# A change to a kernel

A Trainium2 kernel in raw Bass. Each change is traced through the code before it is run; then its result is given, and at the end why.

## The inputs

From the reference program:

~~~python
kernel_name = 'mk_conv_seq_d2_conv_nchw512_r2_9a7dbc'
~~~

The reference program's inputs, by name, type and shape:

~~~text
x: float32 [8, 256, 32, 32]
L0_conv_gamma: float32 [1, 256, 1, 1]
L0_conv_w_qkv: float32 [768, 256]
L0_conv_w_out: float32 [256, 256]
L0_conv_cpb_w0: float32 [64, 2]
L0_conv_cpb_b0: float32 [64]
L0_conv_cpb_w1: float32 [64, 64]
L0_conv_cpb_b1: float32 [64]
L0_conv_cpb_w2: float32 [8, 64]
L0_conv_cpb_b2: float32 [8]
L1_conv_Wf: float32 [32, 256]
L1_conv_bf: float32 [32]
L1_conv_Wg: float32 [32, 256]
L1_conv_bg: float32 [32]
L1_conv_Wh: float32 [256, 256]
L1_conv_bh: float32 [256]
L1_conv_gamma: float32 [1]
~~~

## The kernel

This version passes the check below. Parts that the changes do not touch are left out, as marked.

~~~python
from contextlib import ExitStack
import numpy as np
import concourse.bass as bass
from concourse import mybir
ALU = mybir.AluOpType
ACT = mybir.ActivationFunctionType
AX_X = mybir.AxisListType.X
F32 = mybir.dt.float32
F32R = mybir.dt.float32r
P = 128
HD = 32
HG = P // HD
# ... lines 13 to 16 left out
HP = HG // 2
P_SLOTS = 5
PV_LAG = 2
def two_layer_attention(nc, x, gamma, w_qkv, w_out, w0, b0, w1, b1, w2, b2,
                        Wf, bf, Wg, bg, Wh, bh, gamma1, rel_log, ident_in, out):
    B, C, H, W = x.shape
    N = H * W
    KC = C // P
    NT = N // P
    HALF = 512
    NHALF = N // HALF
    G = C // P
    ROWS = P // W
    DY, DX = 2 * H - 1, 2 * W - 1
# ... lines 31 to 34 left out
    KS = 3 * HD
    TG = NHALF * NT
    x_dram = x.rearrange("b (k p) h w -> b p k (h w)", p=P)
    out_dram = out.rearrange("b (k p) h w -> b p k (h w)", p=P)
    table_dram = nc.dram_tensor("bias_table", [G * HG, DY * DX], F32)
    q_dram = nc.dram_tensor("q_parts", [2, HG, HD, N], F32)
    k_dram = nc.dram_tensor("k_parts", [2, HG, HD, N], F32)
    lines_dram = nc.dram_tensor("bias_lines", [W, G * HG, DY, W], F32)
    with ExitStack() as ctx:
        def sb(name, shape, dt=F32):
            return ctx.enter_context(nc.sbuf_tensor(name, shape, dt))
        def sem(name):
            return ctx.enter_context(nc.semaphore(name))
        psum = ctx.enter_context(nc.psum_tensor("psum", [P, 8, HALF], F32))
        def pair(bank):
            return psum[:, bank:bank + 2, :].rearrange("p a b -> p (a b)")
        ident = sb("ident", [P, P])
        mean_w = sb("mean_w", [P, P])
        eps_col = sb("eps_col", [P, 1])
        wqkvT = sb("wqkvT", [P, KC, 3 * C])
        woutT = sb("woutT", [P, G, C])
        whT = sb("whT", [P, KC, C])
        wfgT = sb("wfgT", [P, KC, 2, KS])
        bfg = sb("bfg", [KS, 2])
        bh_all = sb("bh_all", [P, C])
        gamma_col = sb("gamma_col", [P, KC])
        gamma1_col = sb("gamma1_col", [P, 1])
        bias_lines = sb("bias_lines_sb", [P, G * HG, NA * W])
        xn = sb("xn", [P, KC, N])
        st = sb("st", [P, 2, N], F32R)
        q_stack = sb("q_stack", [KS + 2, G, HG, N], F32R)
        k_stack = sb("k_stack", [KS + 2, HG, N], F32R)
        vT = sb("vT", [P, NT, C])
# ... lines 68 to 75 left out
        biased = sb("biased", [P, BIASED, N])
        probs = sb("probs", [P, P_SLOTS, 2, HALF])
        o = sb("o", [P, G, N])
        x1 = sb("x1", [P, KC, N])
        fg_stack = sb("fg_stack", [KS, 2, N], F32R)
        nmax1 = sb("nmax1", [P, NT])
        l1 = sb("l1", [P, NT])
        rl1 = sb("rl1", [P, NT])
# ... lines 84 to 90 stand in the diff
        wq_raw = wraw[:, 0:6 * C].rearrange("p (t c) -> p t c", c=C)
        wo_raw = wraw[:, 6 * C:8 * C].rearrange("p (t c) -> p t c", c=C)
        wh_raw = wraw[:, 8 * C:10 * C].rearrange("p (t c) -> p t c", c=C)
        wf_raw = wraw[0:C8, 10 * C:11 * C]
        wg_raw = wraw[0:C8, 11 * C:12 * C]
        mlp = wraw[0:D0, 12 * C:]
        w0T, w1_raw, w1T = mlp[0:2, 0:D0], mlp[:, D0:2 * D0], mlp[:, 2 * D0:3 * D0]
        w2T, w2_raw = mlp[:, 3 * D0:3 * D0 + G * HG], mlp[0:G * HG, 4 * D0:5 * D0]
        b0_col, b1_col = mlp[:, 5 * D0:5 * D0 + 1], mlp[:, 5 * D0 + 1:5 * D0 + 2]
        b2_col = mlp[0:G * HG, 5 * D0 + 2:5 * D0 + 3]
# ... lines 101 to 104 left out
        assert MC * MSTEPS == DY * DX and MC <= HALF
        rel_sb = room[0:2, 0:DY * DX]
        table_sb = room[0:G * HG, DY * DX:2 * DY * DX]
# ... lines 108 to 124 left out
        x_loaded = counted("x_loaded", 16)
# ... lines 126 to 128 left out
        q_stored = counted("q_stored", G * 16)
        q_loaded = counted("q_loaded", G * Q_DMAS)
        k_stored = counted("k_stored", G * 16)
        k_loaded = counted("k_loaded", G * K_DMAS)
        rows_loaded = counted("rows_loaded", G * 32)
        y_stored = counted("y_stored", 16)
        TENSOR = dict(mean_mm=1, var_mm=1, qk_mm=2 * G, v_mm=NT, a_mm=G * HG * NT, shift_mm=G, s_mm=G * TG * HP,
                      pv_mm=G * TG, proj_mm=KC * NHALF, fg_mm=2, h_mm=NT, s1_mm=NT, sa_mm=NT)
        VECTOR = dict(centered=KC, normed=KC, lo_ready=2 * G, a_max=G * HG * NT, scaled=G, shifted=2 * G, split_hi=G,
                      parts_ready=G, bias_added=G * TG * HP, x1_ready=KC * NHALF, fg_lo=2, h_ready=NT,
                      nmax1_ready=NT, rl1_ready=NT, hs_ready=NT, y_ready=KC * NHALF)
        SCALAR = dict(squared=KC, rstd_ready=2, hi_ready=2 * G, v_ready=NT, sum_ready=G * HG * NT, ln_ready=2 * G,
                      rows_ready=G, probs_ready=G * TG * HP, o_ready=G * NHALF, fg_hi=2, e1_ready=NT)
        for kind in (TENSOR, VECTOR, SCALAR):
            for name, n in kind.items():
                counted(name, n)
        lines_loaded = sem("lines_loaded")
        per_batch = {name: k for name, (s, k) in credit.items()}
        SEMS = {name: s for name, (s, k) in credit.items()}
        def need(eng, name, b, n):
            value = b * per_batch[name] + (per_batch[name] + n)
            if isinstance(value, int):
                if value > 0:
                    eng.wait_ge(SEMS[name], value)
            elif eng is nc.sync:
                need_beside(eng, (lines_stored, 16 * W), (name, b, n))
            else:
                eng.wait_ge(SEMS[name], value)
        def need_beside(eng, constant, *waits):
            values = [(name, b * per_batch[name] + (per_batch[name] + n)) for name, b, n in waits]
            values = [(name, v if isinstance(v, int) else eng.to_reg(v)) for name, v in values]
            eng.wait_ge(*constant)
            for name, v in values:
# ... lines 162 to 186 stand in the diff
                if kind in LAYER_1:
                    if not first:
                        yield kind, arg, b - 1
                elif kind in AHEAD or (kind in QK and g == 1):
                    if not last:
                        yield kind, arg, b + 1
                else:
# ... lines 194 to 218 stand in the diff
                    if kind in kinds:
                        yield kind, arg, B - 1
        def batches(eng, body):
            body(0, first=True, last=False)
            with eng.Fori(1, B - 1) as b:
                body(b, first=False, last=False)
            body(B - 1, first=False, last=True)
        SN = TG * HP
        KCHUNKS = (0, 3 * NT // 4 * P, N)
        block = ctx.enter_context(nc.Block())
        @block.sync
        def _(sp):
            for name in ("x_loaded", "res_loaded", "q_stored", "q_loaded", "k_stored", "k_loaded", "rows_loaded",
                         "y_stored"):
                sp.sem_inc(SEMS[name], per_batch[name])
            sp.dma_start(xn[:], x_dram[0]).then_inc(x_loaded, 16)
            n = 0
            for dst, src in (
# ... lines 237 to 241 left out
                (bh_all[:], bh.rearrange("(a c) -> a c", a=1).broadcast_to((P, C))),
# ... lines 243 to 249 left out
            ):
                sp.dma_start(dst, src).then_inc(weights_loaded, 16)
                n += 1
            for part in range(KS // HD):
                sp.dma_start(bfg[part * HD:(part + 1) * HD, 0:1],
                             bf.rearrange("(a b) -> a b", b=1)).then_inc(weights_loaded, 16)
                sp.dma_start(bfg[part * HD:(part + 1) * HD, 1:2],
# ... lines 257 to 263 left out
            for x in range(W):
                src = table_dram.ap().rearrange("h (a w) -> h a w", w=DX)[:, :, W - 1 - x:2 * W - 1 - x]
                sp.dma_start(lines_dram.ap()[x], src).then_inc(lines_stored, 16)
# ... lines 267 to 271 left out
            def through_dram(dram, store_sem):
                sp.dma_start(dram.ap().rearrange("l h d n -> (h d) l n"), st[:].bitcast(F32)).then_inc(store_sem, 16)
            def q_rows(b, g, stacks_done):
                need(sp, "lo_ready", b, 2 * g + 1)
# ... lines 276 to 282 left out
            def k_out(b, g):
                need(sp, "lo_ready", b, 2 * g + 2)
                need(sp, "k_loaded", b, g * K_DMAS)
                through_dram(k_dram, k_stored)
            def k_in(b, g, chunk):
                need(sp, "k_stored", b, 16 * (g + 1))
                cols = slice(KCHUNKS[chunk], KCHUNKS[chunk + 1])
                for r, part in enumerate((0, 1, 0)):
                    sp.dma_start(k_stack[r * HD:(r + 1) * HD, :, cols].bitcast(F32),
                                 k_dram.ap()[part, :, :, cols].rearrange("h d n -> d h n")).then_inc(k_loaded, 16)
            def shift_to_stack(b, g):
                need(sp, "rows_ready", b, g + 1)
                for part in range(2):
                    sp.dma_start(q_stack[KS + part:KS + part + 1, g].bitcast(F32)
# ... lines 297 to 299 left out
            def residual_in(b):
                need(sp, "y_stored", b, 0)
                sp.dma_start(x1[:], x_dram[b]).then_inc(res_loaded, 16)
            def result_out(b):
                need(sp, "y_ready", b, KC * NHALF)
                sp.dma_start(out_dram[b], x1[:]).then_inc(y_stored, 16)
            q_rows(0, 0, ("s_mm", -1, SN))
            k_out(0, 0)
# ... lines 308 to 321 stand in the diff
                    k_in(b, 1, chunk)
                if not last:
                    q_rows(b + 1, 0, ("s_mm", b, SN))
                    k_out(b + 1, 0)
# ... lines 326 to 337 stand in the diff
        def _(pe):
            for name in TENSOR:
                pe.sem_inc(SEMS[name], per_batch[name])
            pe.wait_ge(weights_loaded, 16 * N_WEIGHTS)
            pe.wait_ge(consts_set, 1)
            turned = 0
            for src in tiles_to_turn((wq_raw, wo_raw, wh_raw), (wf_raw, wg_raw), (w0_raw, w1_raw, w2_raw)):
                rows, cols = src.shape
                if turned >= 8:
                    pe.wait_ge(w_kept, turned - 7)
                pe.transpose(psum[0:cols, turned % 8, 0:rows], src, ident[0:rows, 0:rows]).then_inc(w_turned, 1)
# ... lines 349 to 351 left out
            for m in range(MSTEPS):
                if m:
                    pe.wait_ge(mlp_act, 2 * m)
                pe.matmul(psum[0:D0, 0, 0:MC], w0T, rel_sb[:, m * MC:(m + 1) * MC], start=True,
                          stop=True).then_inc(mlp_mm, 1)
                pe.wait_ge(mlp_act, 2 * m + 1)
                pe.matmul(psum[0:D0, 1, 0:MC], w1T, h_a, start=True, stop=True).then_inc(mlp_mm, 1)
                pe.wait_ge(mlp_act, 2 * m + 2)
                if m:
# ... lines 361 to 431 stand in the diff
                    mm.then_inc(SEMS["h_mm"], 1)
                elif kind == "s1":
                    if arg == 0:
                        need(pe, "fg_lo", b, 2)
                    bank = slot_free(("s1", arg), b + 1, g, first, tail)
                    for half in range(NHALF):
                        mm = pe.matmul(psum[:, bank + half, :], fg_stack[:, 0, arg * P:(arg + 1) * P],
# ... lines 439 to 457 stand in the diff
                    if item[1] < 2:
                        need(pe, "bias_added", B - 1, G * SN)
                    else:
                        need(pe, "e1_ready", B - 1, item[1] - 1)
                    return 2 * (item[1] % 2)
                prior = before_in_slot(g, first, item)
                if prior is None:
                    need(pe, "bias_added", b, g * SN)
                elif prior[0] == "a":
                    need(pe, "a_max", b, g * A_TILES + prior[1] + 1)
                else:
                    need(pe, "e1_ready", b - 1, prior[1] + 1)
                return bank_of(g, first, item)
            def rows_phase(b, g, first, last):
                need(pe, "q_loaded", b, (g + 1) * Q_DMAS)
                need(pe, "k_loaded", b, (g + 1) * K_DMAS)
                for m in range(A_TILES):
                    h, t = divmod(m, NT)
                    bank = slot_free(("a", m), b, g, first)
                    for half in range(NHALF):
                        mm = pe.matmul(psum[:, bank + half, :], q_stack[0:KS, g, h, t * P:(t + 1) * P],
                                       back(k_stack[0:KS, h, :], half * HALF, HALF, N), start=True, stop=True)
                    mm.then_inc(SEMS["a_mm"], 1)
                    for kind, arg, e in side_work(g, b, m, first, last):
                        do(kind, arg, e, g, first, last)
                for kind, arg, e in side_work(g, b, TAIL, first, last):
                    do(kind, arg, e, g, first, last)
# ... lines 485 to 487 left out
                pe.matmul(psum[0:2 * HG * NT, 0, 0:P], shift_parts[:].rearrange("p l m -> p (l m)"), ident[:],
                          start=True, stop=True).then_inc(SEMS["shift_mm"], 1)
            def columns_phase(b, g, first, last):
                for q in range(TG + PV_LAG):
                    if q < TG:
                        t, half = divmod(q, NHALF)
                        for j in range(HP):
                            n = q * HP + j
# ... lines 496 to 503 stand in the diff
                                mm = pe.matmul(psum[:, PAIR_BANKS[n % S_SLOTS] + i, :],
                                               k_stack[:, 2 * j + i, t * P:(t + 1) * P],
                                               back(q_stack[:, g, 2 * j + i, :], half * HALF, HALF, N),
                                               start=True, stop=True)
                            mm.then_inc(SEMS["s_mm"], 1)
# ... lines 509 to 519 stand in the diff
                            mm = pe.matmul(psum[h * HD:(h + 1) * HD, 4 + half, :],
                                           vT[:, t, (g * HG + h) * HD:(g * HG + h + 1) * HD],
# ... lines 522 to 534 stand in the diff
                do(kind, arg, b, 1, False, False, tail=True)
        @block.scalar
        def _(act):
# ... lines 538 to 544 stand in the diff
                        need(act, "centered", b, k + 1)
                        nc.scalar.activation(squares[:, k, :], xn[:, k, :], ACT.Square).then_inc(SEMS["squared"], 1)
                elif kind == "rstd":
                    need(act, "var_mm", b, 1)
                    need(act, "proj_mm", b - 2, KC * NHALF)
# ... lines 550 to 586 stand in the diff
                        need(act, "a_max", b, g * A_TILES + m + 1)
                        nc.scalar.activation(biased[:, m % BIASED, :], biased[:, m % BIASED, :], ACT.Exp, scale=-1.0,
# ... lines 589 to 595 stand in the diff
                    need(act, "ln_ready", b, 2 * g + 1)
                    nc.scalar.activation(invsum[:], lnsum[:], ACT.Exp, scale=-1.0).then_inc(SEMS["ln_ready"], 1)
# ... lines 598 to 603 stand in the diff
                            need(act, "pv_mm", b, g * TG + (n - P_SLOTS) // HP + 1)
                        elif n == 0:
                            need(act, "pv_mm", b, g * TG)
                            need(act, "sa_mm", b - 2 + g, NT)
                        nc.scalar.activation(probs[:, n % P_SLOTS], biased[:, n % BIASED, :]
                                             .rearrange("p (i n) -> p i n", i=2),
                                             ACT.Exp).then_inc(SEMS["probs_ready"], 1)
                    if g == 0:
                        need(act, "proj_mm", b - 1, KC * NHALF)
                    elif not last:
                        need(act, "normed", b + 1, KC)
                    for half in range(NHALF):
                        need(act, "pv_mm", b, g * TG + TG - NHALF + half + 1)
                        nc.scalar.copy(o[:, g, half * HALF:(half + 1) * HALF],
# ... lines 618 to 624 stand in the diff
                dve.sem_inc(SEMS[name], per_batch[name])
            nc.vector.memset(mean_w[:], 1.0 / C)
            nc.vector.memset(k_stack[KS:KS + 2].bitcast(F32), 1.0)
            nc.vector.memset(eps_col[:], EPS).then_inc(consts_set, 1)
            dve.wait_ge(weights_loaded, 16 * N_WEIGHTS)
            turned = 0
            def turned_in(rows, cols):
                nonlocal turned
                turned += 1
                dve.wait_ge(w_turned, turned)
                return psum[0:cols, (turned - 1) % 8, 0:rows]
            for t in range(3 * KC):
                for k in range(KC):
                    nc.vector.tensor_scalar(wqkvT[:, k, t * P:(t + 1) * P], turned_in(P, P), gamma_col[:, k:k + 1],
                                            None, ALU.mult).then_inc(w_kept, 1)
            for dst in (woutT, whT):
# ... lines 641 to 643 left out
            for t in range(2):
                for k in range(KC):
                    src = turned_in(C8, P)
                    for part in range(KS // HD):
                        last = nc.vector.tensor_copy(wfgT[:, k, t, part * HD:(part + 1) * HD], src)
                    last.then_inc(w_kept, 1)
            nc.vector.tensor_copy(w0T, turned_in(D0, 2)).then_inc(w_kept, 1)
            nc.vector.tensor_copy(w1T, turned_in(D0, D0)).then_inc(w_kept, 1)
            nc.vector.tensor_copy(w2T, turned_in(G * HG, D0)).then_inc(w_kept, 1)
            added = 0
            for m in range(MSTEPS):
                for layer, (bank, col, dst) in enumerate(((0, b0_col, h_a), (1, b1_col, h_b))):
                    dve.wait_ge(mlp_mm, 3 * m + layer + 1)
                    nc.vector.tensor_scalar(h_sum, psum[0:D0, bank, 0:MC], col, None,
# ... lines 658 to 663 left out
                nc.vector.tensor_scalar(table_sb[:, m * MC:(m + 1) * MC], psum[0:G * HG, 2, 0:MC], b2_col, None, ALU.add).then_inc(table_ready, 1)
            def do(kind, arg, b, g, first, tail=False):
                if kind == "centre":
                    need(dve, "mean_mm", b, 1)
                    for k in range(KC):
                        nc.vector.tensor_tensor(xn[:, k, :], xn[:, k, :], pair(4),
                                                ALU.subtract).then_inc(SEMS["centered"], 1)
                elif kind == "norm":
                    need(dve, "rstd_ready", b, 2)
# ... lines 673 to 685 stand in the diff
                    cols = slice(half * HALF, (half + 1) * HALF)
# ... lines 687 to 700 stand in the diff
                    if arg == 0:
                        need(dve, "pv_mm", b + 1, 0 if tail else TG)
                    need(dve, "h_mm", b, arg + 1)
                    nc.vector.tensor_tensor(hT[:, arg, :], psum[:, 4 + arg % 2, 0:C], bh_all[:],
                                            ALU.add).then_inc(SEMS["h_ready"], 1)
                elif kind == "max1":
                    bank = 2 * (arg % 2) if tail else bank_of(g, first, ("s1", arg))
                    need(dve, "s1_mm", b, arg + 1)
                    nc.vector.tensor_reduce(nmax1[:, arg:arg + 1], pair(bank), AX_X, ALU.max,
                                            negate=True).then_inc(SEMS["nmax1_ready"], 1)
                elif kind == "scale_h":
                    need(dve, "e1_ready", b, arg + 1)
                    nc.vector.reciprocal(rl1[:, arg:arg + 1], l1[:, arg:arg + 1]).then_inc(SEMS["rl1_ready"], 1)
                    need(dve, "rl1_ready", b, arg + 1)
                    need(dve, "h_ready", b, NT)
                    if arg >= 2:
                        need(dve, "sa_mm", b, arg - 1)
                    nc.vector.tensor_scalar(hs[:, arg % 2, :], hT[:, arg, :], rl1[:, arg:arg + 1], None,
                                            ALU.mult).then_inc(SEMS["hs_ready"], 1)
                elif kind == "add_y":
                    need(dve, "sa_mm", b, NT)
                    for c in range(KC):
                        for half in range(NHALF):
                            cols = slice(half * HALF, (half + 1) * HALF)
# ... lines 725 to 731 stand in the diff
                    for m in range(A_TILES):
                        h, t = divmod(m, NT)
                        a0 = (H - ROWS - ROWS * t) * W
                        free = (("sum_ready", b, g * A_TILES + m - BIASED + 1) if m >= BIASED else
                                ("probs_ready", b, g * SN))
                        need_beside(dve, (lines_loaded, 16 * ROWS), ("a_mm", b, g * A_TILES + m + 1), free)
                        nc.vector.tensor_tensor_reduce(biased[:, m % BIASED, :], pair(bank_of(g, first, ("a", m))),
                                                       bias_lines[:, g * HG + h, a0:a0 + N], -1.0, BIG, ALU.add,
                                                       ALU.min, nmax[:, m:m + 1]).then_inc(SEMS["a_max"], 1)
                        for kind, arg, e in side_work(g, b, m, first, last):
                            do(kind, arg, e, g, first)
                    need(dve, "a_max", b, (g + 1) * A_TILES)
# ... lines 744 to 758 left out
                    for kind, arg, e in side_work(g, b, TAIL, first, last):
                        do(kind, arg, e, g, first)
                    for n in range(SN):
                        q, j = divmod(n, HP)
                        t, half = divmod(q, NHALF)
                        a0 = (half * (H // NHALF) - ROWS * t + H - ROWS) * W
                        need(dve, "s_mm", b, g * SN + n + 1)
                        if n >= BIASED:
                            need(dve, "probs_ready", b, g * SN + n - BIASED + 1)
                        elif n == 0:
                            need(dve, "sum_ready", b, (g + 1) * A_TILES)
                        bank = PAIR_BANKS[n % S_SLOTS]
                        nc.vector.tensor_tensor(biased[:, n % BIASED, :].rearrange("p (i n) -> p i n", i=2),
                                                psum[:, bank:bank + 2, :],
                                                bias_lines[:, g * HG + 2 * j:g * HG + 2 * j + 2, a0:a0 + HALF],
                                                ALU.add).then_inc(SEMS["bias_added"], 1)
            batches(dve, element)
            for kind, arg, b in alone(LAYER_1):
                do(kind, arg, b, 1, False, tail=True)
N_WEIGHTS = 16 + 6
def back(ap, start, count, total):
    first = total - 1 - start
    stop = first - count
    return ap[:, first:(stop if stop >= 0 else None):-1]
def tiles_to_turn(square, narrow, small):
    for raw in square:
# ... lines 785 to 800 left out
def kernel(**inputs):
# ... lines 802 to 807 left out
    for name, a in named:
        arrays[f"in_{name}_dram"] = a
        args.append(nc.dram_tensor(f"in_{name}_dram", a.shape, mybir.dt.from_np(a.dtype), kind="ExternalInput").ap())
    for i, (shape, dtype) in enumerate(_OUTS):
        args.append(nc.dram_tensor(f"out_{i}_dram", shape, mybir.dt.from_np(np.dtype(dtype)),
# ... lines 813 to 816 left out
~~~

## The check

Each version is built for the chip and then run in the instruction-level simulator with its race detector on. The run must end, and the outputs must be finite and agree with the reference within bounds. A version can fail by a data race, a semaphore race, a deadlock, NaN or inf, wrong values, a read of memory that it has not written, or a refusal by the build. The simulator fills memory that was never written with NaN and refuses most reads of bytes that still belong to an earlier tile.

## Change 1, to the kernel above

~~~diff
--- before.py
+++ after.py
@@ -84,7 +84,7 @@
         squares = st[:].bitcast(F32)
         lnvar = o[:, 1, :]
         rstd = o[:, 1, :]
-        attn1 = probs[:, 0:2].rearrange("p s h n -> p s (h n)")
+        attn1 = (probs[:, 0].rearrange("p h n -> p (h n)"), probs[:, 1].rearrange("p h n -> p (h n)"), o[:, 1, :])
         hT = probs[:, 2:4].rearrange("p s h n -> p (s h n)").rearrange("p (t c) -> p t c", c=C)
         hs = probs[:, 4, 0].rearrange("p (s c) -> p s c", c=C)
         wraw = probs[:].rearrange("p s h n -> p (s h n)")
@@ -162,25 +162,29 @@
                 eng.wait_ge(SEMS[name], v)
         A_TILES = HG * NT
         TAIL = A_TILES
-        side_0 = [(t, "v", t) for t in range(NT)]
-        side_0 += [(8, "q", 0), (9, "q", 1), (10, "split_q", 0), (11, "k", 0), (12, "k", 1), (15, "split_k", 0)]
-        side_0 += [(16 + j, "proj", j) for j in range(KC * NHALF)]
-        side_0 += [(17 + j, "add_x", j) for j in range(KC * NHALF)]
-        side_0 += [(21, "f", 0), (22, "f", 1), (23, "split_f", 0), (25, "g", 0), (26, "g", 1), (27, "split_g", 0)]
-        side_1 = [(0, "mean", 0), (1, "centre", 0), (2, "square", 0), (3, "var", 0), (4, "rstd", 0), (5, "norm", 0)]
-        side_1 += [(6, "q", 0), (7, "q", 1), (8, "split_q", 0), (8, "k", 0), (9, "k", 1), (12, "split_k", 0)]
-        side_1 += [(12 + t // 2, "h", t) for t in range(NT)]
-        side_1 += [(12 + (t + 1) // 2, "keep_h", t) for t in range(NT)]
-        THREE = 16
+        QUANTA = 4
+        side_0 = [(i, "q", i) for i in range(QUANTA)] + [(3, "high_q", 0), (5, "low_q", 0)]
+        side_0 += [(4 + i, "k", i) for i in range(QUANTA)] + [(9, "high_k", 0), (11, "low_k", 0)]
+        side_0 += [(8 + t, "v", t) for t in range(NT)] + [(7 + t, "keep_v", t) for t in range(NT)]
+        side_0 += [(14 + i, "proj", i) for i in range(KC * NHALF * G)]
+        side_0 += [(15 + 2 * j, "add_x", j) for j in range(KC * NHALF)]
+        side_0 += [(20 + i, "mean", i) for i in range(QUANTA)] + [(23, "centre", 0), (24, "square", 0)]
+        side_0 += [(24 + i, "f", i) for i in range(QUANTA)] + [(27, "high_f", 0), (29, "low_f", 0)]
+        side_0 += [(28 + i, "var", i) for i in range(QUANTA)] + [(31, "rstd", 0), (TAIL, "norm", 0)]
+        side_0 += [(TAIL, "g", i) for i in range(QUANTA)] + [(TAIL, "high_g", 0), (TAIL, "low_g", 0)]
+        side_1 = [(i, "q", i) for i in range(QUANTA)] + [(3, "high_q", 0), (5, "low_q", 0)]
+        side_1 += [(4 + i, "k", i) for i in range(QUANTA)] + [(9, "high_k", 0), (11, "low_k", 0)]
+        side_1 += [(8 + t, "h", t) for t in range(NT)] + [(8 + t, "keep_h", t) for t in range(NT)]
         for t in range(NT):
-            side_1 += [(16 + 2 * t, "s1", t), (16 + 2 * t, "max1", t), (17 + 2 * t, "scale_h", t),
-                       (18 + 2 * t, "sa", 2 * t), (19 + 2 * t if t + 1 < NT else TAIL, "sa", 2 * t + 1)]
+            side_1 += [(12 + 2 * t, "s1", t), (12 + 2 * t, "max1", t), (12 + 2 * t, "exp1", t),
+                       (14 + 2 * t, "scale_h", t)]
+            side_1 += [(16 + 2 * t + i // 2, "sa", QUANTA * t + i) for i in range(QUANTA)]
         side_1 += [(TAIL, "add_y", 0)]
-        LAYER_1 = ("proj", "add_x", "f", "split_f", "g", "split_g", "h", "keep_h", "s1", "max1", "scale_h", "sa",
-                   "add_y")
+        LAYER_1 = ("proj", "add_x", "f", "high_f", "low_f", "g", "high_g", "low_g", "h", "keep_h", "s1", "max1",
+                   "exp1", "scale_h", "sa", "add_y")
         AHEAD = ("mean", "centre", "square", "var", "rstd", "norm")
-        QK = ("q", "k", "split_q", "split_k")
-        def side_work(g, b, m, first, last, at_once=False):
+        QK = ("q", "high_q", "low_q", "k", "high_k", "low_k")
+        def side_work(g, b, m, first, last):
             for at, kind, arg in (side_0, side_1)[g]:
                 if at != m:
                     continue
@@ -194,25 +198,21 @@
                     yield kind, arg, b
         PAIR_BANKS = (0, 2, 6)
         S_SLOTS = len(PAIR_BANKS)
+        PAIR_BANKS = (0, 2, 6)
+        S_SLOTS = len(PAIR_BANKS)
         def ring(g, first):
-            items, slots = [], []
+            items = []
             for m in range(A_TILES):
-                count = S_SLOTS if g == 0 or first or m < THREE else S_SLOTS - 1
-                now = [("a", m)]
+                items.append(("a", m))
                 if g == 1 and not first:
-                    now += [("s1", arg) for at, kind, arg in side_1 if at == m and kind == "s1"]
-                for item in now:
-                    items.append(item)
-                    slots.append((slots[-1] + 1) % count if slots else 0)
-            return items, slots
+                    items += [("s1", arg) for at, kind, arg in side_1 if at == m and kind == "s1"]
+            return items
         def bank_of(g, first, item):
-            items, slots = ring(g, first)
-            return PAIR_BANKS[slots[items.index(item)]]
+            return PAIR_BANKS[ring(g, first).index(item) % 2]
         def before_in_slot(g, first, item):
-            items, slots = ring(g, first)
+            items = ring(g, first)
             n = items.index(item)
-            before = [i for i in range(n) if slots[i] == slots[n]]
-            return items[before[-1]] if before else None
+            return items[n - 2] if n >= 2 else None
         def alone(kinds):
             for schedule in (side_0, side_1):
                 for at, kind, arg in sorted(schedule, key=lambda entry: entry[0]):
@@ -308,14 +308,12 @@
             k_in(0, 0, 0)
             k_in(0, 0, 1)
             def element(b, first, last):
-                if not first:
-                    residual_in(b - 1)
                 q_rows(b, 1, ("s_mm", b, 0))
+                k_out(b, 1)
                 if not last:
                     need(sp, "v_mm", b, NT)
                     need(sp, "qk_mm", b, 2 * G)
                     sp.dma_start(xn[:], x_dram[b + 1]).then_inc(x_loaded, 16)
-                k_out(b, 1)
                 shift_to_stack(b, 0)
                 for chunk in range(2):
                     need(sp, "s_mm", b, KCHUNKS[chunk + 1] // P * NHALF * HP)
@@ -326,12 +324,12 @@
                 shift_to_stack(b, 1)
                 if not first:
                     result_out(b - 1)
+                residual_in(b)
                 if not last:
                     for chunk in range(2):
                         need(sp, "s_mm", b, SN + KCHUNKS[chunk + 1] // P * NHALF * HP)
                         k_in(b + 1, 0, chunk)
             batches(sp, element)
-            residual_in(B - 1)
             result_out(B - 1)
             sp.wait_ge(y_stored, 16 * (B + 1))
         @block.tensor
@@ -361,71 +359,68 @@
                     pe.wait_ge(table_ready, m)
                 pe.matmul(psum[0:G * HG, 2, 0:MC], w2T, h_b, start=True, stop=True).then_inc(mlp_mm, 1)
             pe.wait_ge(table_ready, MSTEPS)
-            def halves(b, stage, arg, first_bank, lhsT, rhs, done):
-                for k in range(KC):
-                    mm = pe.matmul(psum[:, first_bank + arg, :] if stage != "fg" else psum[0:KS, first_bank + arg, :],
-                                   lhsT(k), rhs(k), start=(k == 0), stop=(k == KC - 1))
-                if done:
+            def product(quantum, bank, lhsT, src, done, rows=P):
+                half, k = divmod(quantum, KC)
+                mm = pe.matmul(psum[0:rows, bank + half, :], lhsT(k), src[:, k, half * HALF:(half + 1) * HALF],
+                               start=(k == 0), stop=(k == KC - 1))
+                if quantum == NHALF * KC - 1:
                     mm.then_inc(SEMS[done], 1)
-            def tokens(src, arg):
-                return lambda k: src[:, k, arg * HALF:(arg + 1) * HALF]
             def do(kind, arg, b, g, first, last, tail=False):
                 if kind == "mean":
-                    need(pe, "x_loaded", b, 16)
-                    need(pe, "o_ready", b - 1, NHALF)
-                    for half in range(NHALF):
-                        halves(b, kind, half, 4, lambda k: mean_w[:], tokens(xn, half), None if half == 0 else "mean_mm")
+                    if arg == 0:
+                        need(pe, "x_loaded", b, 16)
+                        need(pe, "v_ready", b - 1, NT)
+                    product(arg, 4, lambda k: mean_w[:], xn, "mean_mm")
                 elif kind == "var":
-                    need(pe, "squared", b, KC)
-                    for half in range(NHALF):
-                        halves(b, kind, half, 4, lambda k: mean_w[:], tokens(squares, half),
-                               None if half == 0 else "var_mm")
-                elif kind == "q":
-                    need(pe, "normed", b, KC)
-                    if g == 0:
-                        need(pe, "v_ready", b, NT)
+                    if arg == 0:
+                        need(pe, "squared", b, KC)
+                    product(arg, 4, lambda k: mean_w[:], squares, "var_mm")
+                elif kind in ("q", "k"):
                     ng = 1 - g
-                    halves(b, kind, arg, 4, lambda k: wqkvT[:, k, ng * P:(ng + 1) * P], tokens(xn, arg),
-                           "qk_mm" if arg else None)
-                elif kind == "k":
-                    ng = 1 - g
-                    need(pe, "lo_ready", b, 2 * ng + 1)
-                    halves(b, kind, arg, 4, lambda k: wqkvT[:, k, C + ng * P:C + (ng + 1) * P], tokens(xn, arg),
-                           "qk_mm" if arg else None)
+                    t = ("q", "k").index(kind)
+                    if arg == 0:
+                        need(pe, "normed", b, KC)
+                        name, full = (("o_ready", G * NHALF), ("bias_added", G * SN))[t]
+                        need(pe, name, b - 1, full if ng else full // 2)
+                    product(arg, 4 + 2 * t, lambda k: wqkvT[:, k, t * C + ng * P:t * C + (ng + 1) * P], xn, "qk_mm")
                 elif kind == "v":
-                    if arg < 2:
-                        need(pe, "o_ready", b, 0)
-                    else:
+                    if arg == 0:
+                        need(pe, "lo_ready", b, 3)
+                    elif arg >= 2:
                         need(pe, "v_ready", b, arg - 1)
                     for k in range(KC):
                         mm = pe.matmul(psum[:, 4 + arg % 2, 0:C], xn[:, k, arg * P:(arg + 1) * P],
                                        wqkvT[:, k, 2 * C:3 * C], start=(k == 0), stop=(k == KC - 1))
                     mm.then_inc(SEMS["v_mm"], 1)
                 elif kind == "proj":
+                    j, gg = divmod(arg, G)
+                    c, half = divmod(j, NHALF)
                     if arg == 0:
                         need(pe, "o_ready", b, G * NHALF)
-                        if not tail:
+                        if tail:
+                            need(pe, "bias_added", b, G * SN)
+                        else:
                             need(pe, "lo_ready", b + 1, 4)
-                    elif arg >= 2:
-                        need(pe, "x1_ready", b, arg - 1)
-                    c, half = divmod(arg, NHALF)
-                    halves(b, kind, arg % 2, 4, lambda gg: woutT[:, gg, c * P:(c + 1) * P], tokens(o, half), "proj_mm")
+                    elif j >= 2 and gg == 0:
+                        need(pe, "x1_ready", b, j - 1)
+                    mm = pe.matmul(psum[:, 6 + j % 2, :], woutT[:, gg, c * P:(c + 1) * P],
+                                   o[:, gg, half * HALF:(half + 1) * HALF], start=(gg == 0), stop=(gg == G - 1))
+                    if gg == G - 1:
+                        mm.then_inc(SEMS["proj_mm"], 1)
                 elif kind in ("f", "g"):
                     t = ("f", "g").index(kind)
                     if arg == 0:
                         need(pe, "x1_ready", b, KC * NHALF)
                         if t:
                             need(pe, "fg_lo", b, 1)
-                    halves(b, "fg", arg, 4, lambda k: wfgT[:, k, t, :], tokens(x1, arg), "fg_mm" if arg else None)
+                    product(arg, 6, lambda k: wfgT[:, k, t, :], x1, "fg_mm", rows=KS)
                 elif kind == "h":
                     if arg >= 2:
                         need(pe, "h_ready", b, arg - 1)
-                    elif tail:
-                        need(pe, "fg_lo", b, 2)
                     elif last:
                         need(pe, "o_ready", b + 1, NHALF)
-                    else:
-                        need(pe, "lo_ready", b + 2, 2)
+                    elif not tail:
+                        need(pe, "lo_ready", b + 2, 1)
                     for k in range(KC):
                         mm = pe.matmul(psum[:, 4 + arg % 2, 0:C], x1[:, k, arg * P:(arg + 1) * P], whT[:, k, :],
                                        start=(k == 0), stop=(k == KC - 1))
@@ -439,19 +434,20 @@
                                        fg_stack[:, 1, half * HALF:(half + 1) * HALF], start=True, stop=True)
                     mm.then_inc(SEMS["s1_mm"], 1)
                 elif kind == "sa":
-                    t, c = divmod(arg, KC)
+                    t, i = divmod(arg, QUANTA)
+                    c, half = divmod(i, NHALF)
                     if arg == 0:
                         need(pe, "h_ready", b, NT)
-                        if tail:
-                            need(pe, "bias_added", b, G * SN)
-                        else:
-                            need(pe, "a_max", b + 1, A_TILES + THREE)
-                    need(pe, "hs_ready", b, t + 1)
-                    for half in range(NHALF):
-                        mm = pe.matmul(psum[:, 4 + 2 * c + half, :], hs[:, t % 2, c * P:(c + 1) * P],
-                                       attn1[:, t % 2, half * HALF:(half + 1) * HALF],
-                                       start=(t == 0), stop=(t == NT - 1))
-                    if c == KC - 1:
+                        if last:
+                            need(pe, "bias_added", b + 1, SN)
+                        elif not tail:
+                            need(pe, "lo_ready", b + 2, 2)
+                    if i == 0:
+                        need(pe, "hs_ready", b, t + 1)
+                    mm = pe.matmul(psum[:, 4 + 2 * c + half, :], hs[:, t % 2, c * P:(c + 1) * P],
+                                   attn1[t % 3][:, half * HALF:(half + 1) * HALF],
+                                   start=(t == 0), stop=(t == NT - 1))
+                    if i == QUANTA - 1:
                         mm.then_inc(SEMS["sa_mm"], 1)
             def slot_free(item, b, g, first, tail=False):
                 if tail:
@@ -496,8 +492,13 @@
                             if n == 0:
                                 need(pe, "rows_ready", b, g + 1)
                                 need(pe, "rows_loaded", b, 32 * (g + 1))
-                            elif n == 2 and g == 1 and not first:
-                                need(pe, "y_ready", b - 1, KC * NHALF)
+                            elif n == 2:
+                                if first:
+                                    need(pe, "lo_ready", b + g, 4 - 2 * g)
+                                elif g == 0:
+                                    need(pe, "fg_lo", b - 1, 2)
+                                else:
+                                    need(pe, "y_ready", b - 1, KC * NHALF)
                             elif n >= S_SLOTS:
                                 need(pe, "bias_added", b, g * SN + n - S_SLOTS + 1)
                             for i in range(2):
@@ -509,11 +510,13 @@
                     if q >= PV_LAG:
                         t, half = divmod(q - PV_LAG, NHALF)
                         if q == PV_LAG:
-                            if g == 0 or not last:
-                                need(pe, "lo_ready", b + g, 4 - 2 * g)
                             if g == 0:
-                                need(pe, "fg_lo", b - 1, 2)
-                            elif not first:
+                                need(pe, "v_ready", b, NT)
+                                if not last:
+                                    need(pe, "rstd_ready", b + 1, 1)
+                            elif first:
+                                need(pe, "lo_ready", b + 1, 1)
+                            else:
                                 need(pe, "y_ready", b - 1, KC * NHALF)
                         need(pe, "probs_ready", b, g * SN + (q - PV_LAG + 1) * HP)
                         for h in range(HG):
@@ -522,13 +525,12 @@
                                            probs[:, ((q - PV_LAG) * HP + h // 2) % P_SLOTS, h % 2, :],
                                            start=(t == 0), stop=(t == NT - 1))
                         mm.then_inc(SEMS["pv_mm"], 1)
-            for kind, arg in (("mean", 0), ("var", 0), ("q", 0), ("q", 1), ("k", 0), ("k", 1)):
-                do(kind, arg, 0, 1, True, False)
+            for kind in ("mean", "var", "q", "k"):
+                for quantum in range(QUANTA):
+                    do(kind, quantum, 0, 1, True, False)
             def element(b, first, last):
                 for g in range(G):
                     rows_phase(b, g, first, last)
-                    if g == 0:
-                        need(pe, "v_ready", b, NT)
                     columns_phase(b, g, first, last)
             batches(pe, element)
             for kind, arg, b in alone(LAYER_1):
@@ -538,7 +540,7 @@
             nc.scalar.preload_act_table_set("natural_log_exp_and_others")
             for name in SCALAR:
                 act.sem_inc(SEMS[name], per_batch[name])
-            def do(kind, arg, b, g, first, tail=False):
+            def do(kind, arg, b, g, first, last, tail=False):
                 if kind == "square":
                     need(act, "k_stored", b - 1, 16 * G)
                     for k in range(KC):
@@ -550,37 +552,39 @@
                     nc.scalar.activation(lnvar, pair(4), ACT.Ln, bias=eps_col[:, 0:1]).then_inc(SEMS["rstd_ready"], 1)
                     need(act, "rstd_ready", b, 1)
                     nc.scalar.activation(rstd, lnvar, ACT.Exp, scale=-0.5).then_inc(SEMS["rstd_ready"], 1)
-                elif kind == "split_q":
+                elif kind == "high_q":
                     need(act, "qk_mm", b, 2 * (1 - g) + 1)
                     need(act, "k_stored", b, 16 * (1 - g))
                     nc.scalar.activation(st[:, 0, ::-1], pair(4), ACT.Copy, scale=SCALE).then_inc(SEMS["hi_ready"], 1)
-                elif kind == "split_k":
+                elif kind == "high_k":
                     need(act, "qk_mm", b, 2 * (1 - g) + 2)
                     need(act, "q_stored", b, 16 * (2 - g))
-                    nc.scalar.activation(st[:, 0, :], pair(4), ACT.Copy).then_inc(SEMS["hi_ready"], 1)
-                elif kind == "v":
+                    nc.scalar.activation(st[:, 0, :], pair(6), ACT.Copy).then_inc(SEMS["hi_ready"], 1)
+                elif kind == "keep_v":
                     if arg == 0:
                         need(act, "pv_mm", b, 0)
                     need(act, "v_mm", b, arg + 1)
                     nc.scalar.copy(vT[:, arg, :], psum[:, 4 + arg % 2, 0:C]).then_inc(SEMS["v_ready"], 1)
-                elif kind in ("split_f", "split_g"):
-                    t = ("split_f", "split_g").index(kind)
+                elif kind in ("high_f", "high_g"):
+                    t = ("high_f", "high_g").index(kind)
                     need(act, "fg_mm", b, t + 1)
                     need(act, "s1_mm", b, 0)
-                    nc.scalar.activation(fg_stack[:, t, :], pair(4)[0:KS], ACT.Identity,
+                    nc.scalar.activation(fg_stack[:, t, :], pair(6)[0:KS], ACT.Identity,
                                          bias=bfg[:, t:t + 1]).then_inc(SEMS["fg_hi"], 1)
-                elif kind == "max1":
+                elif kind == "exp1":
                     t = arg
                     bank = 2 * (t % 2) if tail else bank_of(g, first, ("s1", t))
                     need(act, "nmax1_ready", b, t + 1)
                     if t == 0:
                         need(act, "pv_mm", b + 1, 0 if tail else TG)
-                    if t >= 2:
-                        need(act, "sa_mm", b, t - 1)
-                    nc.scalar.activation(attn1[:, t % 2, :], pair(bank), ACT.Exp, bias=nmax1[:, t:t + 1],
+                    if t >= 3:
+                        need(act, "sa_mm", b, t - 2)
+                    if t == 2 and not tail and not last:
+                        need(act, "normed", b + 2, KC)
+                    nc.scalar.activation(attn1[t % 3], pair(bank), ACT.Exp, bias=nmax1[:, t:t + 1],
                                          accum_out=l1[:, t:t + 1]).then_inc(SEMS["e1_ready"], 1)
-            for kind in ("square", "rstd", "split_q", "split_k"):
-                do(kind, 0, 0, 1, True)
+            for kind in ("square", "rstd", "high_q", "high_k"):
+                do(kind, 0, 0, 1, True, False)
             def element(b, first, last):
                 for g in range(G):
                     for m in range(A_TILES):
@@ -589,7 +593,7 @@
                                              bias=nmax[:, m:m + 1],
                                              accum_out=rowsum[:, m:m + 1]).then_inc(SEMS["sum_ready"], 1)
                         for kind, arg, e in side_work(g, b, m, first, last):
-                            do(kind, arg, e, g, first)
+                            do(kind, arg, e, g, first, last)
                     need(act, "sum_ready", b, (g + 1) * A_TILES)
                     need(act, "shifted", b, 2 * g)
                     nc.scalar.activation(lnsum[:], rowsum[:], ACT.Ln).then_inc(SEMS["ln_ready"], 1)
@@ -598,6 +602,8 @@
                     need(act, "shift_mm", b, g + 1)
                     need(act, "rows_loaded", b, 32 * g)
                     nc.scalar.copy(shift_rows[:], psum[0:2 * HG * NT, 0, 0:P]).then_inc(SEMS["rows_ready"], 1)
+                    for kind, arg, e in side_work(g, b, TAIL, first, last):
+                        do(kind, arg, e, g, first, last)
                     for n in range(SN):
                         need(act, "bias_added", b, g * SN + n + 1)
                         if n >= P_SLOTS:
@@ -618,7 +624,7 @@
                                        psum[:, 4 + half, :]).then_inc(SEMS["o_ready"], 1)
             batches(act, element)
             for kind, arg, b in alone(LAYER_1):
-                do(kind, arg, b, 1, False, tail=True)
+                do(kind, arg, b, 1, False, False, tail=True)
         @block.vector
         def _(dve):
             for name in VECTOR:
@@ -673,13 +679,13 @@
                     need(dve, "centered", b, KC)
                     for k in range(KC):
                         nc.vector.tensor_tensor(xn[:, k, :], xn[:, k, :], rstd, ALU.mult).then_inc(SEMS["normed"], 1)
-                elif kind == "split_q":
+                elif kind == "low_q":
                     need(dve, "hi_ready", b, 2 * (1 - g) + 1)
                     nc.vector.scalar_tensor_tensor(st[:, 1, ::-1], pair(4), SCALE, st[:, 0, ::-1].bitcast(F32),
                                                    ALU.mult, ALU.subtract).then_inc(SEMS["lo_ready"], 1)
-                elif kind == "split_k":
+                elif kind == "low_k":
                     need(dve, "hi_ready", b, 2 * (1 - g) + 2)
-                    nc.vector.tensor_tensor(st[:, 1, :], pair(4), st[:, 0, :].bitcast(F32),
+                    nc.vector.tensor_tensor(st[:, 1, :], pair(6), st[:, 0, :].bitcast(F32),
                                             ALU.subtract).then_inc(SEMS["lo_ready"], 1)
                 elif kind == "add_x":
                     c, half = divmod(arg, NHALF)
@@ -687,14 +693,14 @@
                     if arg == 0:
                         need(dve, "res_loaded", b, 16)
                     need(dve, "proj_mm", b, arg + 1)
-                    nc.vector.tensor_tensor(x1[:, c, cols], x1[:, c, cols], psum[:, 4 + arg % 2, :],
+                    nc.vector.tensor_tensor(x1[:, c, cols], x1[:, c, cols], psum[:, 6 + arg % 2, :],
                                             ALU.add).then_inc(SEMS["x1_ready"], 1)
-                elif kind in ("split_f", "split_g"):
-                    t = ("split_f", "split_g").index(kind)
+                elif kind in ("low_f", "low_g"):
+                    t = ("low_f", "low_g").index(kind)
                     lo = 2 - t
                     rows = slice(lo * HD, (lo + 1) * HD)
                     need(dve, "fg_hi", b, t + 1)
-                    nc.vector.scalar_tensor_tensor(fg_stack[rows, t, :], pair(4)[rows], bfg[rows, t:t + 1],
+                    nc.vector.scalar_tensor_tensor(fg_stack[rows, t, :], pair(6)[rows], bfg[rows, t:t + 1],
                                                    fg_stack[rows, t, :].bitcast(F32), ALU.add,
                                                    ALU.subtract).then_inc(SEMS["fg_lo"], 1)
                 elif kind == "keep_h":
@@ -725,7 +731,7 @@
                             nc.vector.scalar_tensor_tensor(x1[:, c, cols], psum[:, 4 + 2 * c + half, :],
                                                            gamma1_col[:, 0:1], x1[:, c, cols], ALU.mult,
                                                            ALU.add).then_inc(SEMS["y_ready"], 1)
-            for kind in ("centre", "norm", "split_q", "split_k"):
+            for kind in ("centre", "norm", "low_q", "low_k"):
                 do(kind, 0, 0, 1, True)
             def element(b, first, last):
                 for g in range(G):
~~~

### Trace

1. Hunks in order:
- `attn1` becomes three slots: probs 0, probs 1, `o[:, 1, :]`.
- Schedules are rewritten with `QUANTA = 4`; kinds split into `high_*`, `low_*`, `keep_v`, `exp1`; `THREE` and `at_once` go.
- The rows ring uses banks 0 and 2 only (`PAIR_BANKS[... % 2]`); `PAIR_BANKS` is set twice alike.
- SP: `k_out(b, 1)` moves before the xn load, `residual_in(b)` to after `result_out(b - 1)`.
- PE: `product` for mean, var, q, k, f, g. Banks: mean/var/q/v/h 4-5, k/proj/f/g 6-7, sa 4-7. The n == 2 and q == PV_LAG waits are changed.
- ACT: reads follow the banks, `exp1` waits differently, and TAIL work is added.
- DVE: `low_k`, `add_x`, `low_f/g` read bank 6.

2. Sizes: the names and asserts fit C=256, N=1024, so KC=2, NT=8, G=2, HG=4, A_TILES=32, TG=16, HP=2, SN=32. `need(name, b, n)` waits for credit k + b·k + n. The initial q's `need(pe, "o_ready", -1, 2)` is -4+4+2=2 against a credit of 4. It is met, as intended.

3. Ring. With g=1 and not first, the items are a0..a12, s1_0 (index 13), a13, a14 (15), s1_1 (16), so s1_t sits at 13+3t. Bank is index%2 and the prior is index-2, which is the same bank. a14 follows s1_0 and waits `e1_ready` 1; s1_1 at 16 follows a13 at 14 and waits `a_max` 14. `exp1` follows `max1` through `nmax1_ready`, so ACT and DVE do not read one bank together. The last s1 is at m=26, so a30 and a31 end both banks. Consistent.

4. Banks 4-5 in g=0. q at m=0: are the pv banks copied out? `o_ready(b-1, 4)` says so. In element 0 the initial `low_q` read of bank 4 is behind `q_loaded`, which rows_phase awaits and which follows `q_stored` and `lo_ready` 1. v_0 waits `lo_ready(b, 3)`, v_2 waits `v_ready` 1. mean at m=20 waits `v_ready` NT; var waits `squared`, which follows `centered`. pv waits `v_ready` and `rstd_ready(b+1, 1)`, the Ln that reads pair(4). Each reader is covered.

5. Banks 4-5 in g=1. q waits `o_ready(b, 2)` (e=b+1, half of 4). h_0 waits `lo_ready(b+1, 1)`, or in the last element `o_ready(b, 2)`. sa waits `h_ready` NT. pv waits `y_ready(b-1)`, or `lo_ready(1, 1)` in the first element. In the tail h follows proj's `o_ready` 4 on PE.

6. Banks 6-7. k in g=0 waits `bias_added(b-1, 64)`, in g=1 `bias_added(b, 32)`. proj waits `lo_ready(b, 4)`, later groups `x1_ready` j-1; f waits `x1_ready` 4 and g waits `fg_lo` 1. The column pair n=2 waits `fg_lo(b-1, 2)` for g=0, `y_ready(b-1)` for g=1, and `lo_ready` when first. sa on bank 6 waits `lo_ready(b+1, 2)`, or in the last element `bias_added(b, 32)`. Does a group lose its partial sum to another start flag? The Trainium skill's PSUM page says `first_mm` clears the whole bank in the written quadrants. Each product runs its quanta k=0,1 in one bank with nothing else there between them. proj j=0 holds bank 6 over m=14,15 and j=1 holds bank 7 over 16,17. sa holds 4-7 from m=16 to 31 while a and s1 use only 0 and 2. No clash.

7. New slot `o[:, 1, :]`. `exp1` t=2 writes it at g=1, m=16. Is rstd still being read? `need(act, "normed", b + 2, KC)` with e=b-1 waits for norm of b+1, issued at g=0 TAIL. Is proj(b-1) still reading o? ACT awaited `proj_mm(b-1)` before the g=0 o copy. Readers are sa t=2 and 5; t=5 writes after `sa_mm` 3, so t=2 is read. The g=1 o copy comes after `need(act, "sa_mm", b - 2 + g, NT)`, which is b-1. In the last element no rstd is pending. In the tail, proj precedes x1, f, s1 and nmax1, which ACT follows. All closed.

8. Other slots: t=3 overwrites slot 0 after `sa_mm` 1; t=7 overwrites slot 1 after `sa_mm` 5, while t=4 was its last reader. `hs` keeps two slots with `sa_mm` t-1. hT and hs occupy probs 2-4, separate from attn1.

9. Hang check over rows. ACT `keep_v` 0 at m=7 needs v_0 at PE m=8; PE a8 needs `a_max` 7, whose DVE step m=6 needs only earlier sums, already issued by ACT. `exp1` 3 at ACT m=18 needs sa 0 at PE m=16-17, which needs `scale_h` 0 at DVE m=14. `scale_h` 7 at m=28 needs `sa_mm` 6, PE m=27. sa 7 at m=30-31 follows it. proj 14-21, add_x 15,17,19,21, f from 24, `low_f` 29, g at TAIL: in order.

10. TAIL g=0. PE issues g, needing `fg_lo` 1, then shift. `shifted` is made before DVE TAIL. ACT does Ln, Exp, the row copy, then `high_g`. DVE norm needs `rstd_ready` 2 from ACT m=31, and `low_g` needs `high_g`. PE waits `fg_lo` 2 only at n=2. No cycle. In the drain after the last element, stable sorting puts `scale_h` 0 before `max1` 1 and sa 0 before `s1` 2; `e1` 1 and `hs` 1 precede each.

11. st and xn. `high_k` waits `q_stored`; square waits `k_stored(b, 32)`; high_q of the next batch follows ACT's own `var_mm` wait. The xn load waits `v_mm` and `qk_mm(b, 4)`. norm on xn follows square's read through `rstd_ready`.

12. SP. `residual_in(b)` waits y_stored 16+16b, hence result b-1 stored. No later PE or DVE step touches x1 of b-1, since add_y followed every sa and h. add_x of b in element b+1 waits `res_loaded(b)`; the DMA is issued late in element b. `result_out(b-1)` waits `y_ready` from g=1 TAIL, whose producers need no later SP work. `k_out(b+1, 0)` needs low_k at m=11. One DMA of each kind is in flight on `y_stored` and `res_loaded`.

13. Legality: the third slot is fp32 SBUF like probs, rhs [128, 512]; no space is added. ScalarE may read pair(6). `THREE` has no remaining printed use.

14. No fault appeared. The riskiest new access is `exp1` t=2 writing `o[:, 1, :]` over rstd, closed by `need(act, "normed", b + 2, KC)` and later by the `sa_mm` wait before the probs. BIASED and some shift lines are left out, leaving slight doubt. The forecast is a pass.

Verdict before the run: it passes the check (chance of passing: 83 in 100).

### Result

The version deadlocked.

~~~text
DeadlockException: Deadlock detected!
simulate(): machine quiescent with 13 timeline(s) still parked — deadlock:
  Core 0: DVE waits for an instruction of its own.
  The program has branches, so an instruction said to be still to come may never run.
  Core 0: DVE is stuck at I-5666 (TensorScalarPtr, kernel.py:724): h_ready (Sem143) is 15 and must be >= 16. DVE I-5593 (TensorTensor, kernel.py:710) adds 1 on each pass of its loop, and DVE is stuck in that loop at I-5666; 23 more instructions would add to it.
  Core 0: SP is stuck at I-320 (DMACopy, kernel.py:296): rows_ready (Sem154) is 5 and must be >= 6. ACT I-3590 (TensorCopy, kernel.py:604) adds 1 on each pass of its loop, and ACT is stuck in that loop at I-3816; 3 more instructions would add to it.
  Core 0: PL is stuck at I-6623 (Even
~~~

## Trying a fix

The DVE line names `scale_h`'s tensor_scalar at `need(dve, "h_ready", b, NT)`. With b=0 the target is 0·8+8+8 = 16; the count 15 is credit 8 plus seven `keep_h` steps. The new `side_1` puts `keep_h` 7 at m=15 but `scale_h` 0 at m=14, through `(14 + 2 * t, "scale_h", t)`, so DVE waits for an instruction behind it on its own queue. The SP line's `rows_ready` 5 against 6 is a consequence: ACT must first finish the g=1 rows. The message is cut at PL. This repair is to put `scale_h` 0 behind `keep_h` 7. At 15 + 2t it does: `keep_h` stands earlier in the list for m=15. `alone` sorts the same list, so the drain is mended too, and no wait changes.

~~~diff
--- before.py
+++ after.py
@@ -178,5 +178,5 @@
         for t in range(NT):
             side_1 += [(12 + 2 * t, "s1", t), (12 + 2 * t, "max1", t), (12 + 2 * t, "exp1", t),
-                       (14 + 2 * t, "scale_h", t)]
+                       (15 + 2 * t, "scale_h", t)]
             side_1 += [(16 + 2 * t + i // 2, "sa", QUANTA * t + i) for i in range(QUANTA)]
         side_1 += [(TAIL, "add_y", 0)]
~~~

At m=15 DVE now issues `keep_h` 7 before `scale_h` 0. `sa` of token tile t starts on PE at m=16+2t, one step after its `scale_h`; `exp1` 3 at m=18 needs `sa` work of m=16 and 17, and `scale_h` 7 at m=29 needs `sa_mm` 6 from m=27. No space or count changes. The risk is a race or value fault elsewhere in the large change that the early deadlock hid, and the unprinted `BIASED`. Chance of passing: 80 in 100.

The patched version passed the check.

The pass confirms that moving `scale_h` one row step later ends the deadlock, and that no second fault showed in this check; the patched version was not run on a chip. The patch cures the fault. It gives up one step of the earlier `scale_h` placement that the change set. The kept `NT` wait is stricter than the data needs, since `scale_h` reads only `hT[:, arg, :]`. No other printed place needs the same mend.

## Why change 1 failed

The deciding rule is in-order issue: a wait on an engine can never be met by an increment that stands later on that same engine's queue. The Trainium skill's page on DVE state across instructions calls the DVE's queue one in-order queue. The passing kernel was protected by its schedule: the last `keep_h` stood at 12 + 8 // 2 = 16 and `scale_h` 0 at 17. A chip would hang too (not run).

The trace in hindsight. Step 9 went wrong. It used "`scale_h` 0 at DVE m=14" as a link in the chain for `exp1` 3, yet never counted the step's own `need(dve, "h_ready", b, NT)` against `keep_h` 7 at 8 + 7. Both schedule entries are in the diff, and the wait is in the printed `scale_h` branch.

Step 10 repeated the omission. Its account of the drain listed `scale_h` 0 without its `h_ready` wait. `alone` sorts by the same positions, so the drain would have blocked likewise; the failing run did not get that far.

Step 5 relied on `h_ready` NT only for PE, where `h` and `sa` stand in a workable order. Step 14 ranked a memory access as the riskiest place, though the changed schedule numbers were. The patched version alters only one of those numbers, and it passed.

To carry over. When a software-pipeline schedule is renumbered, list for each engine every wait of each moved step, and check that any increments made on that same engine, up to the full count such as `NT`, come at an earlier position.
